# A change to a kernel

A Trainium2 kernel in Tile for eight cores. Each change is traced through the code before it is run; then its result is given, and at the end why.

## The inputs

From the reference program:

~~~python
kernel_name = 'mk_macaron_d1_jaxref_r8_3406a5'
~~~

The reference program's inputs, by name, type and shape, before any split over the cores:

~~~text
L0_attn_x: bfloat16 [4, 512, 128]
L0_attn_Wq: bfloat16 [128, 1024]
L0_attn_Wk: bfloat16 [128, 1024]
L0_attn_Wv: bfloat16 [128, 1024]
L0_attn_Wo: bfloat16 [1024, 128]
L0_ffn_router_w: bfloat16 [128, 8]
L0_ffn_w1: bfloat16 [8, 128, 128]
L0_ffn_w2: bfloat16 [8, 128, 128]
L0_ffn_shared_gate_up: bfloat16 [128, 256]
L0_ffn_shared_down: bfloat16 [128, 128]
L0_ffn_shared_gate_w: bfloat16 [128, 1]
~~~

## The kernel

This version passes the check below.

~~~python
import concourse.bass as bass
import concourse.tile as tile
from concourse import mybir
from concourse.masks import make_identity
F32 = mybir.dt.float32
BF = mybir.dt.bfloat16
H = mybir.dt.float16
ALU = mybir.AluOpType
ACT = mybir.ActivationFunctionType
AX = mybir.AxisListType
BIG = 1.0e30
def input_shard_spec():
    return {"L0_attn_x": (("core_a", "core_b"), None, None)}
def kernel(tc, ins, outs):
    nc = tc.nc
    out = outs[0]
    x_d = ins["L0_attn_x"]
    with (
        tc.tile_pool(name="const", bufs=1) as cp,
        tc.tile_pool(name="work", bufs=2) as wp,
        tc.tile_pool(name="psum", bufs=1, space=bass.MemoryType.PSUM) as pp,
    ):
        pid = nc.partition_id()
        half = pid & 1
        x_sb = cp.tile([128, 4, 128], BF, name="x_sb")
        nc.sync.dma_start(out=x_sb[:], in_=x_d[0].rearrange("(p t) d -> p t d", p=128))
        rw = cp.tile([128, 9], BF, name="rw")
        nc.scalar.dma_start(out=rw[:, 0:8], in_=ins["L0_ffn_router_w"][:, :])
        nc.scalar.dma_start(out=rw[:, 8:9], in_=ins["L0_ffn_shared_gate_w"][:, :])
        w1 = cp.tile([128, 8, 128], BF, name="w1")
        nc.sync.dma_start(out=w1[:], in_=ins["L0_ffn_w1"].rearrange("e d f -> d e f"))
        sgu = cp.tile([128, 256], BF, name="sgu")
        nc.sync.dma_start(out=sgu[:], in_=ins["L0_ffn_shared_gate_up"][:, :])
        w2 = cp.tile([128, 8, 128], BF, name="w2")
        nc.sync.dma_start(out=w2[:], in_=ins["L0_ffn_w2"].rearrange("e f d -> f e d"))
        sd = cp.tile([128, 128], BF, name="sd")
        nc.sync.dma_start(out=sd[:], in_=ins["L0_ffn_shared_down"][:, :])
        wq = cp.tile([128, 1024], BF, name="wq")
        nc.sync.dma_start(out=wq[:], in_=ins["L0_attn_Wq"][:, :])
        wk = cp.tile([128, 1024], BF, name="wk")
        nc.sync.dma_start(out=wk[:], in_=ins["L0_attn_Wk"][:, :])
        wv = cp.tile([128, 1024], BF, name="wv")
        nc.sync.dma_start(out=wv[:], in_=ins["L0_attn_Wv"][:, :])
        wo = cp.tile([128, 8, 128], BF, name="wo")
        nc.sync.dma_start(out=wo[:], in_=ins["L0_attn_Wo"].rearrange("(p r) n -> r p n", r=128))
        nc.scalar.preload_act_table_set("natural_log_exp_and_others")
        ident = cp.tile([128, 128], H, name="ident")
        make_identity(nc, ident[:])
        ind8 = cp.tile([128, 8], H, name="ind8")
        ind8f = cp.tile([128, 8], F32, name="ind8f")
        nc.vector.tensor_reduce(out=ind8f[:], in_=ident[:].rearrange("p (j i) -> p j i", i=16), axis=AX.X, op=ALU.add)
        nc.vector.tensor_copy(ind8[:], ind8f[:])
        indP = cp.tile([128, 8, 16], H, name="indP")
        nc.gpsimd.memset(indP[:], 0.0)
        for r0 in (0, 64):
            nc.gpsimd.tensor_copy(indP[r0:r0 + 8], ident[r0:r0 + 8, r0:r0 + 8].unsqueeze(2).to_broadcast([8, 8, 16]))
        NG = 32
        rst = cp.tile([128, NG], F32, name="rst")
        nc.vector.memset(rst[:], 0.0)
        nc.vector.memset(rst[:].rearrange("p (a j) -> p a j", j=8)[:, :, 0:1], -BIG)
        gns, dds = [], []
        for k in range(3):
            gn = cp.tile([128, 2, 2, 64], H, name=f"gn{k}")
            nc.gpsimd.memset(gn[:], 0.0)
            gns.append(gn)
            dd = cp.tile([128, 2, 4, 8], F32, name=f"dd{k}")
            nc.gpsimd.memset(dd[:, 0], -BIG)
            nc.gpsimd.memset(dd[:, 1], 0.0)
            dds.append(dd)
        msk = cp.tile([128, NG], F32, name="msk")
        nc.gpsimd.memset(msk[:], 1.0)
        nc.gpsimd.memset(msk[:].rearrange("p (a j) -> p a j", j=8)[:, :, 7:8], 0.0)
        last = {}
        def after(a, b):
            tc.add_manual_dep(a.ins, b.ins.name, mybir.DependencyInfo(mybir.DependencyClass.NoSync, mybir.DependencyReason.DATA), reason="order")
        def load_set(name):
            i = nc.scalar.preload_act_table_set(name)
            if "act" in last:
                after(i, last["act"])
            last["set"] = i
        def act(*a, **k):
            i = nc.scalar.activation(*a, **k)
            if "set" in last:
                after(i, last["set"])
            last["act"] = i
            return i
        def layernorm(xin, T, nm):
            st = wp.tile([128, T, 6], F32, name=f"st_{nm}")
            mv = wp.tile([128, T, 2], F32, name=f"mv_{nm}")
            for t in range(T):
                nc.vector.bn_stats(out=st[:, t, :], in_=xin[:, t, :])
            for t in range(T):
                nc.vector.bn_aggr(out=mv[:, t, :], in_=st[:, t, :])
            rs = wp.tile([128, T], F32, name=f"rs_{nm}")
            ve = wp.tile([128, T], F32, name=f"ve_{nm}")
            nc.vector.tensor_scalar(out=ve[:], in0=mv[:, :, 1], scalar1=1e-5, scalar2=None, op0=ALU.add)
            act(rs[:], ve[:], ACT.Ln)
            act(rs[:], rs[:], ACT.Exp, scale=-0.5)
            if nm != "b":
                load_set("silu_and_others")
            xn = wp.tile([128, T, 128], H, name=f"xn_{nm}")
            for t in range(T):
                nc.vector.tensor_scalar(out=xn[:, t, :], in0=xin[:, t, :], scalar1=mv[:, t, 0:1], scalar2=rs[:, t:t + 1], op0=ALU.subtract, op1=ALU.mult)
            ps = pp.tile([128, T * 128], H, name=f"tp_{nm}", tag="m")
            for t in range(T):
                nc.tensor.transpose(ps[:, t * 128:(t + 1) * 128], xn[:, t, :], ident[:])
            xnT = wp.tile([128, T * 128], H, name=f"xnT_{nm}")
            nc.vector.tensor_copy(xnT[:], ps[:])
            return xnT
        def ffn(xnT, T, nm):
            n = T * 128
            lgp = pp.tile([128, T, 9], F32, name=f"lg_{nm}", tag="m")
            for t in range(T):
                nc.tensor.matmul(lgp[:, t, :], lhsT=xnT[:, t * 128:(t + 1) * 128], rhs=rw[:], start=True, stop=True)
            L = wp.tile([128, T, 9], F32, name=f"L_{nm}")
            nc.vector.tensor_copy(L[:], lgp[:])
            m8 = wp.tile([128, T, 8], F32, name=f"m8_{nm}")
            for t in range(T):
                nc.vector.max(out=m8[:, t, :], in_=L[:, t, 0:8])
            ex = wp.tile([128, T, 8], F32, name=f"ex_{nm}")
            nc.vector.tensor_tensor(out=ex[:], in0=L[:, :, 0:8], in1=m8[:, :, 0:1].to_broadcast([128, T, 8]), op=ALU.subtract)
            th = wp.tile([128, T, 9], F32, name=f"th_{nm}")
            act(th[:, :, 0:8], ex[:], ACT.Tanh, scale=0.5)
            act(th[:, :, 8:9], L[:, :, 8:9], ACT.Tanh, scale=0.5)
            dn = wp.tile([128, T, 8], F32, name=f"dn_{nm}")
            nc.vector.tensor_scalar(out=dn[:], in0=th[:, :, 0:8], scalar1=-1.0, scalar2=1.0, op0=ALU.mult, op1=ALU.add)
            nc.vector.reciprocal(dn[:], dn[:])
            nc.vector.scalar_tensor_tensor(out=ex[:], in0=th[:, :, 0:8], scalar=1.0, in1=dn[:], op0=ALU.add, op1=ALU.mult)
            den = wp.tile([128, T, 1], F32, name=f"den_{nm}")
            nc.vector.tensor_reduce(out=den[:], in_=ex[:], axis=AX.X, op=ALU.add)
            nc.vector.tensor_scalar(out=den[:], in0=den[:], scalar1=2.0, scalar2=None, op0=ALU.mult)
            rec = wp.tile([128, T, 1], F32, name=f"rec_{nm}")
            nc.vector.reciprocal(rec[:], den[:])
            mk = wp.tile([128, T, 8], F32, name=f"mk_{nm}")
            nc.vector.tensor_tensor(out=mk[:], in0=L[:, :, 0:8], in1=m8[:, :, 1:2].to_broadcast([128, T, 8]), op=ALU.is_ge)
            nc.vector.tensor_tensor(out=mk[:], in0=mk[:], in1=rec[:, :, 0:1].to_broadcast([128, T, 8]), op=ALU.mult)
            cw = wp.tile([128, T, 9], H, name=f"cw_{nm}")
            nc.vector.tensor_tensor(out=cw[:, :, 0:8], in0=ex[:], in1=mk[:], op=ALU.mult)
            nc.vector.tensor_scalar(out=cw[:, :, 8:9], in0=th[:, :, 8:9], scalar1=0.25, scalar2=0.25, op0=ALU.mult, op1=ALU.add)
            ec = 1024 // n
            y = pp.tile([128, T, 128], F32, name=f"y_{nm}", tag="o")
            def cbt(es):
                cb = pp.tile([128, len(es), n], H, name=f"cb_{nm}", tag="S", bufs=2)
                for i, e in enumerate(es):
                    for t in range(T):
                        nc.tensor.transpose(cb[:, i, t * 128:(t + 1) * 128], cw[:, t, e:e + 1].to_broadcast([128, 128]), ident[:])
                return cb
            def down(hc, es):
                for i, e in enumerate(es):
                    for t in range(T):
                        nc.tensor.matmul(y[:, t, :], lhsT=hc[:, i, t * 128:(t + 1) * 128], rhs=(w2[:, e, :] if e < 8 else sd[:]), start=(e == 0 and t == 0), stop=(e == 8), skip_group_check=True)
            for e0 in range(0, 8, ec):
                es = list(range(e0, e0 + ec))
                h = pp.tile([128, ec, n], F32, name=f"h_{nm}", tag="ST", bufs=2)
                for i, e in enumerate(es):
                    nc.tensor.matmul(h[:, i, :], lhsT=w1[:, e, :], rhs=xnT[:], start=True, stop=True)
                s = wp.tile([128, ec, n], H, name=f"s_{nm}", bufs=3)
                act(s[:], h[:], ACT.Silu)
                cb = cbt(es)
                hc = wp.tile([128, ec, n], H, name=f"hc_{nm}", bufs=3)
                nc.vector.tensor_tensor(out=hc[:], in0=s[:], in1=cb[:], op=ALU.mult)
                down(hc, es)
            gu = pp.tile([128, 2, n], F32, name=f"gu_{nm}", tag="ST", bufs=2)
            for i in range(2):
                nc.tensor.matmul(gu[:, i, :], lhsT=sgu[:, i * 128:(i + 1) * 128], rhs=xnT[:], start=True, stop=True)
            sg = wp.tile([128, n], H, name=f"sg_{nm}")
            act(sg[:], gu[:, 0, :], ACT.Silu)
            if nm == "a":
                load_set("natural_log_exp_and_others")
            su = wp.tile([128, n], H, name=f"su_{nm}")
            nc.vector.tensor_tensor(out=su[:], in0=sg[:], in1=gu[:, 1, :], op=ALU.mult)
            cb = cbt([8])
            hc = wp.tile([128, 1, n], H, name=f"hcs_{nm}")
            nc.vector.tensor_tensor(out=hc[:], in0=su[:].unsqueeze(1), in1=cb[:], op=ALU.mult)
            down(hc, [8])
            return y
        warm = cp.tile([128, 512], H, name="warm")
        nc.vector.memset(warm[:].bitcast(F32), 0.0)
        wps = pp.tile([128, 512], F32, name="wps", tag="o")
        for _ in range(10):
            nc.tensor.matmul(wps[:], lhsT=warm[:, 0:128], rhs=warm[:], start=True, stop=True)
        xnT = layernorm(x_sb, 4, "a")
        y1 = ffn(xnT, 4, "a")
        x1 = cp.tile([128, 4, 128], F32, name="x1")
        nc.vector.tensor_tensor(out=x1[:], in0=y1[:], in1=x_sb[:], op=ALU.add)
        x2T = layernorm(x1, 4, "b")
        QT = cp.tile([128, 8, 256], H, name="QT")
        KT = cp.tile([128, 8, 512], H, name="KT")
        V = cp.tile([128, 4, 16, 64], H, name="V")
        xq = wp.tile([128, 256], H, name="xq")
        nc.vector.tensor_copy(xq[:], x2T[:, bass.ds(half * 256, 256)])
        x1o = wp.tile([128, 2, 128], F32, name="x1o")
        nc.vector.tensor_copy(x1o[:], x1[:, bass.ds(half * 2, 2), :])
        def projq(p0, n):
            q = pp.tile([128, n, 256], F32, name="pq", tag="ST", bufs=2)
            for i in range(n):
                nc.tensor.matmul(q[:, i, :], lhsT=wq[:, (p0 + i) * 128:(p0 + i + 1) * 128], rhs=xq[:], start=True, stop=True)
            nc.scalar.activation(QT[:, p0:p0 + n, :], q[:], ACT.Copy, scale=0.125)
        def projk(p0, n, eng):
            k = pp.tile([128, n, 512], F32, name="pk", tag="ST", bufs=2)
            for i in range(n):
                nc.tensor.matmul(k[:, i, :], lhsT=wk[:, (p0 + i) * 128:(p0 + i + 1) * 128], rhs=x2T[:], start=True, stop=True)
            eng(KT[:, p0:p0 + n, :], k[:])
        def projv(kt):
            v = pp.tile([128, 2, 512], F32, name="pv", tag="ST", bufs=2)
            for i in range(2):
                nc.tensor.matmul(v[:, i, :], lhsT=x2T[:, kt * 128:(kt + 1) * 128], rhs=wv[:, i * 512:(i + 1) * 512], start=True, stop=True)
            nc.scalar.copy(V[:, kt, :, :].rearrange("p h d -> p (h d)"), v[:].rearrange("p a b -> p (a b)"))
        oT = cp.tile([128, 8, 256], H, name="oT")
        St, bmt, gTt, PTt, rpt, alt, czt, Wt, stt, opt = ({} for _ in range(10))
        def S(p, k):
            qt, par = divmod(k, 2)
            rows = slice(par * 64, par * 64 + 64)
            St[p, k] = pp.tile([128, 512], F32, name="S", tag="S", bufs=2)
            nc.tensor.matmul(St[p, k][:], lhsT=QT[rows, p, qt * 128:(qt + 1) * 128], rhs=KT[rows, p, :], start=True, stop=True)
        def red(p, k):
            if k == 0:
                bmt[p] = wp.tile([128, 4, 8], F32, name="bm", bufs=2)
            nc.vector.tensor_reduce(out=bmt[p][:, k, :], in_=St[p, k][:].rearrange("p (t j i) -> p j t i", j=8, i=16), axis=AX.XY, op=ALU.max)
        def maxes(p):
            m = wp.tile([128, NG], F32, name="m", bufs=2)
            bmt[p, "m"] = m
            nc.vector.tensor_tensor_scan(out=m[:], data0=rst[:], data1=bmt[p][:].rearrange("p a j -> p (a j)"), initial=-BIG, op0=ALU.add, op1=ALU.max)
        def gneg(p):
            g = gns[p % 3][:].rearrange("p a b s -> p (a b) s")[:, :, 0:8]
            m3 = bmt[p, "m"][:].rearrange("p (a j) -> p a j", j=8)
            nc.vector.tensor_scalar(out=g, in0=m3, scalar1=-1.0, scalar2=None, op0=ALU.mult)
            dd = dds[p % 3]
            nc.gpsimd.tensor_tensor(out=dd[:, 0, :, 1:8], in0=g[:, :, 1:8], in1=g[:, :, 0:7], op=ALU.subtract)
            nc.gpsimd.tensor_tensor(out=dd[:, 1, :, 0:7], in0=m3[:, :, 0:7], in1=g[:, :, 1:8], op=ALU.add)
        def gtr(p):
            gp = pp.tile([128, 2, 128], H, name="gp", tag="o")
            for qt in range(2):
                nc.tensor.transpose(gp[:, qt, :], gns[p % 3][:, qt].rearrange("p b s -> p (b s)"), ident[:])
            opt["g"] = gp
        def gev(p):
            gTt[p] = wp.tile([128, 256], H, name="gT", bufs=2)
            nc.scalar.copy(gTt[p][:], opt["g"][:].rearrange("p a b -> p (a b)"))
        def alpha(p):
            alt[p] = wp.tile([128, NG], F32, name="al", bufs=2)
            act(alt[p][:], dds[p % 3][:, 0].rearrange("p a j -> p (a j)"), ACT.Exp)
        def qk(p, kk):
            if kk == 0:
                PTt[p] = wp.tile([128, 2, 4, 256], H, name="PT", bufs=5)
            st = pp.tile([128, 2, 2, 256], F32, name="st", tag="ST", bufs=2)
            stt[p, kk] = st
            for k1 in range(2):
                kt = 2 * kk + k1
                for par in range(2):
                    rows = slice(par * 64, par * 64 + 64)
                    nc.tensor.matmul(st[:, par, k1, :], lhsT=KT[rows, p, kt * 128:(kt + 1) * 128], rhs=QT[rows, p, :], start=(k1 == 0), stop=False, skip_group_check=True)
        def bias(p, kk):
            for k1 in range(2):
                for par in range(2):
                    rows = slice(par * 64, par * 64 + 64)
                    nc.tensor.matmul(stt[p, kk][:, par, k1, :], lhsT=indP[rows].rearrange("p j i -> p (j i)"), rhs=gTt[p][rows, :], start=False, stop=True, skip_group_check=True)
        def pexp(p, kk):
            act(PTt[p][:, :, 2 * kk:2 * kk + 2, :], stt[p, kk][:], ACT.Exp)
        def rsum(p, kk):
            if kk == 0:
                rpt[p] = pp.tile([128, 4, 8], F32, name="rp", tag="o")
            for c in range(4):
                qt, par = divmod(c, 2)
                for kt in (2 * kk, 2 * kk + 1):
                    nc.tensor.matmul(rpt[p][:, c, :], lhsT=PTt[p][:, par, kt, qt * 128:(qt + 1) * 128], rhs=ind8[:], start=(kt == 0 and c == 0), stop=(kt == 3), skip_group_check=True)
        def lscan(p):
            l = wp.tile([128, NG], F32, name="l", bufs=2)
            nc.vector.tensor_tensor_scan(out=l[:], data0=alt[p][:], data1=rpt[p][:].rearrange("p a j -> p (a j)"), initial=0.0, op0=ALU.mult, op1=ALU.add)
            czt[p] = l
        def lnl(p):
            ln = wp.tile([128, NG], F32, name="ln", bufs=2)
            l = czt[p]
            act(ln[:], l[:], ACT.Ln)
            czt[p] = ln
        def wscan(p):
            e = wp.tile([128, NG], F32, name="e", bufs=2)
            nc.vector.tensor_tensor(out=e[:], in0=dds[p % 3][:, 1].rearrange("p a j -> p (a j)"), in1=czt[p][:], op=ALU.subtract)
            lw = wp.tile([128, NG], F32, name="lw", bufs=2)
            nc.vector.tensor_tensor_scan(out=lw[:, ::-1], data0=msk[:, ::-1], data1=e[:, ::-1], initial=0.0, op0=ALU.mult, op1=ALU.add)
            czt[p] = lw
        def wexp(p):
            lw = czt[p]
            w = wp.tile([128, NG], H, name="w", bufs=2)
            act(w[:], lw[:], ACT.Exp)
            czt[p] = w
        def wbc(p, eng=nc.gpsimd):
            w = czt[p]
            w16 = wp.tile([128, 4, 128], H, name="w16", bufs=2)
            eng.tensor_copy(w16[:].rearrange("p a (j i) -> p (a j) i", i=16), w[:].unsqueeze(2).to_broadcast([128, NG, 16]))
            czt[p] = w16
        def wtr(p):
            Wt[p] = pp.tile([128, 2, 256], H, name="W", tag="m")
            for c in range(4):
                qt, par = divmod(c, 2)
                nc.tensor.transpose(Wt[p][:, par, qt * 128:(qt + 1) * 128], czt[p][:, c, :], ident[:])
        def wmul(p, par):
            PT = PTt[p]
            nc.vector.tensor_tensor(out=PT[:, par], in0=PT[:, par], in1=Wt[p][:, par, :].unsqueeze(1).to_broadcast([128, 4, 256]), op=ALU.mult)
        def pv(p, tag="o", bufs=1):
            o = pp.tile([128, 256], F32, name="op", tag=tag, bufs=bufs)
            opt[p] = o
            for kt in range(4):
                for par in range(2):
                    nc.tensor.matmul(o[par * 64:par * 64 + 64, :], lhsT=V[:, kt, 2 * p + par, :], rhs=PTt[p][:, par, kt, :], start=(kt == 0), stop=(kt == 3))
        def oev(p):
            nc.scalar.copy(oT[:, p, :], opt[p][:])
        def wo_acc(ap, p):
            for qt in range(2):
                nc.tensor.matmul(ap[:, qt, :], lhsT=oT[:, p, qt * 128:(qt + 1) * 128], rhs=wo[:, p, :], start=(p == 0 and qt == 0), stop=(p == 7), skip_group_check=True)
        NP = 8
        sc = nc.scalar.copy
        extra = {
            0: [lambda: projk(1, 1, sc), lambda: projq(2, 2), lambda: projk(2, 2, sc), lambda: projv(0)],
            1: [lambda: projv(1)],
            2: [lambda: projk(4, 2, sc), lambda: projq(4, 2)],
            3: [lambda: projv(2), lambda: projv(3)],
            4: [lambda: projk(6, 2, sc), lambda: projq(6, 2)],
        }
        order = tc.manual_schedule()
        order.__enter__()
        projk(0, 1, nc.vector.tensor_copy)
        projq(0, 2)
        S(0, 0)
        S(0, 1)
        for t in range(NP):
            ex = extra.get(t, [])
            if t >= 4:
                pv(t - 3)
            red(t, 0)
            if t >= 2:
                wscan(t - 2)
                wexp(t - 2)
                wbc(t - 2)
            S(t, 2)
            red(t, 1)
            if t >= 4:
                oev(t - 3)
            S(t, 3)
            for f in ex[:2] if t == 0 else ex[:1]:
                f()
            if t == 4:
                pv(0, "ST", 2)
                oev(0)
            red(t, 2)
            if t >= 1:
                rsum(t - 1, 0)
                rsum(t - 1, 1)
            if t + 1 < NP:
                S(t + 1, 0)
            if t >= 2:
                wtr(t - 2)
            red(t, 3)
            for f in ex[2:] if t == 0 else ex[1:]:
                f()
            if t + 1 < NP:
                S(t + 1, 1)
            maxes(t)
            if t >= 1:
                lscan(t - 1)
                lnl(t - 1)
            gneg(t)
            gtr(t)
            gev(t)
            alpha(t)
            qk(t, 0)
            bias(t, 0)
            qk(t, 1)
            bias(t, 1)
            if t == 7:
                wscan(6)
                wexp(6)
                wbc(6)
            pexp(t, 0)
            pexp(t, 1)
            if t >= 2:
                wmul(t - 2, 0)
                wmul(t - 2, 1)
        pv(5, "S", 2)
        wtr(6)
        rsum(7, 0)
        rsum(7, 1)
        oev(5)
        wmul(6, 0)
        wmul(6, 1)
        lscan(7)
        lnl(7)
        pv(6, "S", 2)
        wscan(7)
        wexp(7)
        wbc(7, nc.vector)
        oev(6)
        wtr(7)
        wmul(7, 0)
        wmul(7, 1)
        ap = pp.tile([128, 2, 128], F32, name="ap", tag="ST", bufs=2)
        for p in range(7):
            wo_acc(ap, p)
        pv(7)
        oev(7)
        wo_acc(ap, 7)
        order.__exit__(None, None, None)
        x2 = cp.tile([128, 2, 128], F32, name="x2")
        nc.vector.tensor_tensor(out=x2[:], in0=ap[:], in1=x1o[:], op=ALU.add)
        x3T = layernorm(x2, 2, "c")
        y3 = ffn(x3T, 2, "c")
        mine = cp.tile([128, 2, 128], BF, name="mine")
        nc.vector.tensor_tensor(out=mine[:], in0=y3[:], in1=x2[:], op=ALU.add)
        every = cp.tile([128, 8, 256], BF, name="every")
        with tc.collective(replica_groups=[list(range(8))], shared_outs=[every[:]], sems=1) as cc:
            (recv,) = cc.sems
            inc = cc.remote_dma_broadcast_einops(every[:], mine[:].rearrange("p t d -> p (t d)"), remote_sem=recv, repeat="R p f -> S p R f")
            cc.wait_inc(recv, 16, acquire=[every[:]])
        nc.sync.dma_start(
            out=out.rearrange("b (p h t) d -> p b h (t d)", p=128, h=2),
            in_=every[:].rearrange("p (b h) f -> p b h f", h=2),
        )
~~~

## The check

Each version is built for the chip and then run in the instruction-level simulator with its race detector on. The run must end, and the outputs must be finite and agree with the reference within bounds. A version can fail by a data race, a semaphore race, a deadlock, NaN or inf, wrong values, a read of memory that it has not written, or a refusal by the build. The simulator fills memory that was never written with NaN and refuses most reads of bytes that still belong to an earlier tile. Tile gives a tile its slot at its first write; tiles of one tag take their slots in the order in which the code first writes them, while other ready work may be reordered; a deadlock over slots is found when the kernel is built.

## Change 1, to the kernel above

~~~diff
--- before.py
+++ after.py
@@ -229,7 +229,7 @@
             nc.gpsimd.tensor_tensor(out=dd[:, 0, :, 1:8], in0=g[:, :, 1:8], in1=g[:, :, 0:7], op=ALU.subtract)
             nc.gpsimd.tensor_tensor(out=dd[:, 1, :, 0:7], in0=m3[:, :, 0:7], in1=g[:, :, 1:8], op=ALU.add)
         def gtr(p):
-            gp = pp.tile([128, 2, 128], H, name="gp", tag="o")
+            gp = pp.tile([128, 2, 128], H, name="gp", tag="ST", bufs=2)
             for qt in range(2):
                 nc.tensor.transpose(gp[:, qt, :], gns[p % 3][:, qt].rearrange("p b s -> p (b s)"), ident[:])
             opt["g"] = gp
@@ -272,9 +272,12 @@
             l = czt[p]
             act(ln[:], l[:], ACT.Ln)
             czt[p] = ln
-        def wscan(p):
+        def esub(p):
             e = wp.tile([128, NG], F32, name="e", bufs=2)
             nc.vector.tensor_tensor(out=e[:], in0=dds[p % 3][:, 1].rearrange("p a j -> p (a j)"), in1=czt[p][:], op=ALU.subtract)
+            czt[p] = e
+        def wscan(p):
+            e = czt[p]
             lw = wp.tile([128, NG], F32, name="lw", bufs=2)
             nc.vector.tensor_tensor_scan(out=lw[:, ::-1], data0=msk[:, ::-1], data1=e[:, ::-1], initial=0.0, op0=ALU.mult, op1=ALU.add)
             czt[p] = lw
@@ -322,72 +325,79 @@
         projq(0, 2)
         S(0, 0)
         S(0, 1)
+        S01 = lambda p: (S(p, 0), S(p, 1))
+        red(0, 0)
+        S(0, 2)
+        red(0, 1)
+        S(0, 3)
         for t in range(NP):
             ex = extra.get(t, [])
-            if t >= 4:
-                pv(t - 3)
-            red(t, 0)
-            if t >= 2:
-                wscan(t - 2)
-                wexp(t - 2)
-                wbc(t - 2)
-            S(t, 2)
-            red(t, 1)
-            if t >= 4:
-                oev(t - 3)
-            S(t, 3)
-            for f in ex[:2] if t == 0 else ex[:1]:
-                f()
-            if t == 4:
-                pv(0, "ST", 2)
-                oev(0)
+            if t == 0:
+                ex[0]()
+                ex[1]()
+                ex = ex[2:]
             red(t, 2)
-            if t >= 1:
-                rsum(t - 1, 0)
-                rsum(t - 1, 1)
-            if t + 1 < NP:
-                S(t + 1, 0)
-            if t >= 2:
-                wtr(t - 2)
             red(t, 3)
-            for f in ex[2:] if t == 0 else ex[1:]:
-                f()
-            if t + 1 < NP:
-                S(t + 1, 1)
             maxes(t)
-            if t >= 1:
-                lscan(t - 1)
-                lnl(t - 1)
             gneg(t)
             gtr(t)
             gev(t)
             alpha(t)
+            if t >= 2:
+                wmul(t - 2, 0)
+            if t >= 1:
+                lscan(t - 1)
+                lnl(t - 1)
+            if t >= 2:
+                wmul(t - 2, 1)
+            if t + 1 < NP:
+                S01(t + 1)
             qk(t, 0)
             bias(t, 0)
             qk(t, 1)
             bias(t, 1)
-            if t == 7:
-                wscan(6)
-                wexp(6)
-                wbc(6)
+            if t >= 1:
+                esub(t - 1)
+            if t + 1 < NP:
+                red(t + 1, 0)
+                S(t + 1, 2)
+            if t >= 1:
+                wscan(t - 1)
             pexp(t, 0)
+            if t >= 1:
+                wexp(t - 1)
+                wbc(t - 1)
+            if t >= 4:
+                pv(t - 2)
             pexp(t, 1)
-            if t >= 2:
-                wmul(t - 2, 0)
-                wmul(t - 2, 1)
-        pv(5, "S", 2)
+            if t >= 4:
+                oev(t - 2)
+            if t + 1 < NP:
+                red(t + 1, 1)
+                S(t + 1, 3)
+            if t < NP - 1:
+                if t >= 1:
+                    wtr(t - 1)
+                rsum(t, 0)
+                rsum(t, 1)
+            for f in ex:
+                f()
+            if t == 3:
+                for p in range(2):
+                    pv(p, "ST", 2)
+                    oev(p)
         wtr(6)
         rsum(7, 0)
         rsum(7, 1)
-        oev(5)
-        wmul(6, 0)
-        wmul(6, 1)
         lscan(7)
         lnl(7)
-        pv(6, "S", 2)
+        wmul(6, 0)
+        esub(7)
         wscan(7)
         wexp(7)
-        wbc(7, nc.vector)
+        wbc(7)
+        wmul(6, 1)
+        pv(6, "S", 2)
         oev(6)
         wtr(7)
         wmul(7, 0)
~~~

### Trace

1. Hunks in diff order.
   - `gtr`: the `gp` tile moves from PSUM tag "o" (1 slot) to "ST" (2 slots).
   - `wscan` is split. `esub(p)` writes `e` and stores it in `czt[p]`; `wscan(p)` now reads `czt[p]`.
   - The loop is reordered. `S01` is new, all of `red(0,0)`, `S(0,2)`, `red(0,1)`, `S(0,3)` precede the loop, and the stages `rsum`, `wscan`, `wtr` and `pv` run at other trips. `pv(0)` and `pv(1)` run at t=3 on "ST".
   - The tail: `pv(5,"S",2)` and `oev(5)` are gone, `esub(7)` is added, `wbc(7)` uses the default GpSimd, and `wmul(6,·)` moves.

2. PSUM space. "S" holds 512 fp32, so 2 × 1 bank. "ST" holds at most 1024 fp32 (4 KiB), so 2 × 2 banks. "o" and "m" take 1 bank each. The total is 8 of 8. `gp` is 2×128 fp16 = 512 B, below the "ST" maximum, so the sum does not move.

3. Tag "S", two slots. Does any `S` overwrite a slot before its `red`, or wait for a later one? The order is S00, S01, red00, S02, red01, S03, then at t=0 red02, red03, and only then S10, S11. Next come red10, S12, red11, S13. Trip 4 gives red42, red43, S50, S51, red50, S52, red51, S53. At t=7, red72 and red73 end the run, and `pv(6,"S",2)` finds both slots free. Every third tile follows the read of the first.

4. Tag "ST", two slots, with `gp` added. Before the loop there are `pk` and `pq`, each followed by its evacuation. At t=0, `projk(1,1)` and `projq(2,2)` are each evacuated inside the same function. Then `gtr(0)`, `gev(0)`, `st` (kk=0), `st` (kk=1), both `pexp`, and afterwards `projk(2,2)` and `projv(0)`. The second `st` needs the slot of `gp`, whose only reader `gev(t)` is issued before `qk(t,0)`. The next user after the two `st` tiles comes after `pexp(t,0)` and `pexp(t,1)`. At t=3 the users are `projv(2)`, `projv(3)`, op(0), op(1), each followed by its reader. In the tail only `ap` follows. No cycle over slots exists here.

5. Tag "o", one slot. `rp(t)` is first written in `rsum(t,0)` at the end of trip t and last read by `lscan(t)` early in trip t+1. `pv(t-2)` for t≥4 comes after `lscan(t-1)`, and its reader `oev(t-2)` comes before `rsum(t,0)`. At t=7: `lscan(6)`, `pv(5)`, `oev(5)`, then after the loop `rsum(7)`, `lscan(7)`, and at the end `pv(7)`. If `gp` had stayed on "o", `gtr(t)` would come before `lscan(t-1)` had read `rp(t-1)`, a cycle; the line `tag="ST", bufs=2` removes that.

6. Tag "m", one slot. `wtr(t-1)` at the end of trip t follows `wmul(t-2,0)` and `wmul(t-2,1)` of the same trip. `wtr(6)` stands after the loop, behind `wmul(5,·)` of t=7. `wtr(7)` follows `wmul(6,1)`. Each writer finds the slot read out.

7. The `czt` chain. Trip t≥1 runs `lscan(t-1)` (l), `lnl` (ln), `esub` (e), `wscan` (lw), `wexp` (w), `wbc` (w16), then `wtr` reads w16. For p=0 this all happens at t=1; for p=6 at t=7, with `wtr(6)` after the loop. For p=7 the tail has `lscan`, `lnl`, `esub`, `wscan`, `wexp`, `wbc`, `wtr` in that order. No stage finds the wrong tile under its key, and `esub` subtracts `czt[p]` while it is still ln.

8. Are `dds` and `alt` still intact when read later? `esub(t-1)` reads `dds[(t-1)%3]` after `gneg(t)` wrote `dds[t%3]`, a different buffer; the reuse is `gneg(t+2)`. `alpha(t)` now precedes `lscan(t-1)`, so two `al` tiles live together, and `bufs=2` covers that; `alpha(t+1)` comes after `lscan(t-1)`.

9. Must `rsum` see PT unscaled? `rsum(t)` ends trip t, and `wmul(t,·)` runs at trip t+2. For p=6, `rsum` is at t=6 and `wmul` in the tail; for p=7, `rsum(7)` precedes `wmul(7,0)`. The row sums stay correct.

10. Does `pv` see scaled PT and written V? `pv(0)` and `pv(1)` at t=3 follow `wmul(0)` (t=2) and `wmul(1)` (t=3). V for kt=2 and 3 comes from `projv(2)` and `projv(3)`, run by `for f in ex` just before; kt=0 and 1 come from t=0 and t=1. `pv(2)` at t=4 follows `wmul(2)` in that trip; `pv(5)` at t=7 follows `wmul(5)`. Heads 2 to 5 at t=4 to 7, plus 0, 1, 6, 7, make all eight, and each `oev` precedes its `wo_acc`. PT holds at most four tiles at t=3 and fewer afterwards, against `bufs=5`.

11. Projections before `S`. `S01(1)` at t=0 needs KT[1] from `ex[0]`, run first. `S01(2)` at t=1 needs `projk(2,2)` at the end of t=0. `S01(4)` at t=3 needs the t=2 projections; `S01(6)` at t=5 needs those of t=4. Every read of QT and KT has a writer ahead.

12. Accumulation bits and row tiles. The Trainium skill's PSUM page says a starting matmul clears its whole bank in the quadrants written, and that two row tiles may not write one bank at once. In `st`, `par` picks a 2 KiB bank, so row tile 0 and row tile 64 use separate banks; adjacent `S(p,0)` and `S(p,1)` use separate slots. A slot is reused only after its reader, so `gp`'s fp16 transposes leave nothing that `start=(k1 == 0)` does not clear. `rp` starts once, at c=0, kt=0, alone in its bank.

13. Operands. `wbc(7)` on GpSimd copies w to w16, both SBUF, so the ban on PSUM for that engine is respected. `esub` takes two SBUF inputs starting at partition 0. The activations in the loop use only Exp and Ln from the loaded set, and Copy.

14. Weighing. The riskiest new access is `gp` on "ST" between the projections and the two `st` tiles. It is closed by `gev(t)` standing before `qk(t, 0)`, and for "o" by `lscan(t - 1)` standing before `pv(t - 2)`. No fault was found in order, slots, names or arithmetic; the forecast is that the version passes.

Verdict before the run: it passes the check (chance of passing: 92 in 100).

### Result

The version passed the check.

## Why change 1 passed

A near version read memory that it had not written, or went out of bounds:

~~~text
concourse.bass_interp.WorkerFailure: Worker process crashed during simulation: 1 (exit code 1), 2 (exit code 1), 3 (exit code 1), 4 (exit code 1), 5 (exit code 1), 6 (exit code 1), 7 (exit code 1), 8 (exit code 1)
Worker 1 raised RuntimeError: Attempt to read data for sbuf tensor V_386 (id: 64) accessed memory that's uninitialized
(The other workers' errors are in this exception's `raised`, and on stderr.)
~~~

From that version to this one:

~~~diff
--- before.py
+++ after.py
@@ -368,8 +368,8 @@
                 wexp(t - 1)
                 wbc(t - 1)
-            if t >= 3:
+            if t >= 4:
                 pv(t - 2)
             pexp(t, 1)
-            if t >= 3:
+            if t >= 4:
                 oev(t - 2)
             if t + 1 < NP:
@@ -384,6 +384,7 @@
                 f()
             if t == 3:
-                pv(0, "ST", 2)
-                oev(0)
+                for p in range(2):
+                    pv(p, "ST", 2)
+                    oev(p)
         wtr(6)
         rsum(7, 0)
~~~

The reordered loop could have broken where `pv` reads `V`, and the near version did. `pv(p)` runs over all four `kt`, so it needs every block of `V`, and `extra` writes blocks 2 and 3 only at t=3, through `projv(2)` and `projv(3)`. In the new loop those calls sit in `for f in ex: f()` near the end of the trip, after the place of `pv(t - 2)`.

The near version had `if t >= 3: pv(t - 2)`, so at t=3 `pv(1)` was issued ahead of `projv(2)` and `projv(3)`. Its matmuls for `kt` 2 and 3 read `V[:, 2]` and `V[:, 3]` with no earlier writer in the code, so there was no write for the dependency tracking to order them behind. The message names exactly that tensor: "sbuf tensor V_386 ... uninitialized".

Here `if t >= 4` starts the in-loop `pv` with head pair 2, one trip after `V` is complete. Head pairs 0 and 1 are done by `for p in range(2): pv(p, "ST", 2)`, placed below the `ex` loop of t=3. `wmul(1, 0)` and `wmul(1, 1)` come earlier in that trip, so both pairs also read scaled `PT`.

The deciding rule, a read needs a writer earlier in the code, comes from the code and the message.

The trace in hindsight. The forecast was right. Step 10 decided it: it placed `pv(0)` and `pv(1)` after `projv(2)` and `projv(3)`, "run by `for f in ex` just before", which is what the near version lacked for `pv(1)`. Step 14 named `gp` on "ST" as the riskiest access; that slot order was correctly closed, but the neighbouring failure lay in step 10's place. Step 5 goes too far in calling `gp` on "o" a cycle: `lscan(t-1)` needs nothing that `gtr(t)` or `gev(t)` writes, so the printed code and rules show only that the transposes would have waited for it. Step 10 says heads where `p` numbers pairs of heads, as the index `2 * p + par` shows. Neither point touches the verdict. The pass settles the slot orders of steps 3 to 6 for the build and the simulator; behaviour on a chip was not run.

To carry over. When a software-pipelined loop is shifted so that a consumer moves a trip earlier, list for that consumer every block it reads, including those filled by side work such as `extra`, and find the trip and position at which the last block is written.
